# Attention scratch loads moved from the sync queue to the scalar engine's queue, and the relative-position window re-laid with heads innermost

A Trainium2 kernel in raw Bass, reviewed for correctness before it was run.

## The reference

~~~python
import numpy as np
import jax
import jax.numpy as jnp
def _softmax(x, axis=-1):
    return jax.nn.softmax(x, axis=axis)
def _gelu(x):
    return jax.nn.gelu(x, approximate=True)
def _silu(x):
    return jax.nn.silu(x)
def _sigmoid(x):
    return jax.nn.sigmoid(x)
def _layernorm(x, axis=-1, eps=1e-05):
    m = jnp.mean(x, axis=axis, keepdims=True)
    v = jnp.var(x, axis=axis, keepdims=True)
    return (x - m) / jnp.sqrt(v + eps)
def _scatter_add(tgt, idx, src, axis=0):
    return tgt.at[idx].add(src)
def _segment_sum(src, seg, n):
    return jax.ops.segment_sum(src, seg, n)
kernel_name = 'mk_macaron_d1_jaxref_r8_4dd77e'
def setup_inputs(seed: int=0):
    np.random.seed(seed)
    _w = jnp.asarray
    def _L0_attn_setup():
        import jax, jax.numpy as jnp
        import numpy as np
        from math import sqrt
        HEADS = 16
        MODEL_DIM = 128
        DIM_PER_HEAD = MODEL_DIM // HEADS
        MAX_REL_POS = 32
        ROPE_BASE = 10000.0
        NEG_INF = -1e+18
        def _rope_cos_sin(seq_len, dim):
            inv_freq = 1.0 / ROPE_BASE ** (jnp.arange(0, dim, 2, dtype=jnp.float32) / dim)
            t = jnp.arange(seq_len, dtype=jnp.float32)
            ang = jnp.outer(t, inv_freq)
            return (jnp.cos(ang), jnp.sin(ang))
        def _apply_rotary_interleave(x, cos, sin):
            B, H, L, D = x.shape
            x_ = x.reshape(B, H, L, D // 2, 2)
            xe, xo = (x_[..., 0], x_[..., 1])
            c = cos[None, None, :, :]
            s = sin[None, None, :, :]
            oe = xe * c - xo * s
            oo = xe * s + xo * c
            return jnp.stack([oe, oo], axis=-1).reshape(B, H, L, D)
        key = jax.random.key(seed)
        ks = jax.random.split(key, 6)
        B, L = (2, 128)
        scale = 0.02
        x = jax.random.normal(ks[0], (B, L, MODEL_DIM), dtype=jnp.float32)
        w_q = jax.random.normal(ks[1], (MODEL_DIM, MODEL_DIM), dtype=jnp.float32) * scale
        w_k = jax.random.normal(ks[2], (MODEL_DIM, MODEL_DIM), dtype=jnp.float32) * scale
        w_v = jax.random.normal(ks[3], (MODEL_DIM, MODEL_DIM), dtype=jnp.float32) * scale
        w_o = jax.random.normal(ks[4], (MODEL_DIM, MODEL_DIM), dtype=jnp.float32) * scale
        rel_emb = jax.random.normal(ks[5], (2 * MAX_REL_POS + 1, DIM_PER_HEAD), dtype=jnp.float32) * scale
        return {'x': x, 'w_q': w_q, 'w_k': w_k, 'w_v': w_v, 'w_o': w_o, 'rel_emb': rel_emb}
    _L0_attn_in = _L0_attn_setup()
    def _L0_ffn_setup():
        import jax, jax.numpy as jnp
        import numpy as np
        NUM_EXPERTS = 8
        HIDDEN = 128
        FFN = 512
        BATCH = 2
        SEQ = 256
        key = jax.random.key(seed)
        k_x, k_g, k_u, k_d = jax.random.split(key, 4)
        scale_in = 1.0 / np.sqrt(HIDDEN)
        scale_mid = 1.0 / np.sqrt(FFN)
        return {'hidden_states': jax.random.normal(k_x, (BATCH, SEQ, HIDDEN), dtype=jnp.float32), 'Wg': jax.random.normal(k_g, (NUM_EXPERTS, HIDDEN, FFN), dtype=jnp.float32) * scale_in, 'Wu': jax.random.normal(k_u, (NUM_EXPERTS, HIDDEN, FFN), dtype=jnp.float32) * scale_in, 'Wd': jax.random.normal(k_d, (NUM_EXPERTS, FFN, HIDDEN), dtype=jnp.float32) * scale_mid}
    _L0_ffn_in = _L0_ffn_setup()
    _d = {'L0_attn_x': _L0_attn_in['x'], 'L0_attn_w_q': _L0_attn_in['w_q'], 'L0_attn_w_k': _L0_attn_in['w_k'], 'L0_attn_w_v': _L0_attn_in['w_v'], 'L0_attn_w_o': _L0_attn_in['w_o'], 'L0_attn_rel_emb': _L0_attn_in['rel_emb'], 'L0_ffn_Wg': _L0_ffn_in['Wg'], 'L0_ffn_Wu': _L0_ffn_in['Wu'], 'L0_ffn_Wd': _L0_ffn_in['Wd']}
    _x0 = _d['L0_attn_x']
    _d['L0_attn_x'] = jax.random.normal(jax.random.fold_in(jax.random.key(seed), 1), (8, 512, 128), dtype=_x0.dtype)
    del _x0
    return _d
def reference(L0_attn_x, L0_attn_w_q, L0_attn_w_k, L0_attn_w_v, L0_attn_w_o, L0_attn_rel_emb, L0_ffn_Wg, L0_ffn_Wu, L0_ffn_Wd):
    def _L0_attn_ref(x, w_q, w_k, w_v, w_o, rel_emb):
        import jax, jax.numpy as jnp
        import numpy as np
        from math import sqrt
        HEADS = 16
        MODEL_DIM = 128
        DIM_PER_HEAD = MODEL_DIM // HEADS
        MAX_REL_POS = 32
        ROPE_BASE = 10000.0
        NEG_INF = -1e+18
        def _rope_cos_sin(seq_len, dim):
            inv_freq = 1.0 / ROPE_BASE ** (jnp.arange(0, dim, 2, dtype=jnp.float32) / dim)
            t = jnp.arange(seq_len, dtype=jnp.float32)
            ang = jnp.outer(t, inv_freq)
            return (jnp.cos(ang), jnp.sin(ang))
        def _apply_rotary_interleave(x, cos, sin):
            B, H, L, D = x.shape
            x_ = x.reshape(B, H, L, D // 2, 2)
            xe, xo = (x_[..., 0], x_[..., 1])
            c = cos[None, None, :, :]
            s = sin[None, None, :, :]
            oe = xe * c - xo * s
            oo = xe * s + xo * c
            return jnp.stack([oe, oo], axis=-1).reshape(B, H, L, D)
        B, L, _ = x.shape
        def shape(t):
            return t.reshape(B, L, HEADS, DIM_PER_HEAD).transpose(0, 2, 1, 3)
        q = shape(x @ w_q.T)
        k = shape(x @ w_k.T)
        v = shape(x @ w_v.T)
        cos, sin = _rope_cos_sin(L, DIM_PER_HEAD)
        q = _apply_rotary_interleave(q, cos, sin)
        k = _apply_rotary_interleave(k, cos, sin)
        q = q / sqrt(DIM_PER_HEAD)
        scores = jnp.einsum('bhqd,bhkd->bhqk', q, k)
        pos = jnp.arange(L)
        rel_idx = jnp.clip(pos[None, :] - pos[:, None], -MAX_REL_POS, MAX_REL_POS) + MAX_REL_POS
        rel = rel_emb[rel_idx]
        scores = scores + jnp.einsum('bhqd,qkd->bhqk', q, rel)
        causal = jnp.tril(jnp.ones((L, L), dtype=bool))
        scores = jnp.where(causal[None, None], scores, NEG_INF)
        attn = jax.nn.softmax(scores, axis=-1)
        ctx = jnp.einsum('bhqk,bhkd->bhqd', attn, v)
        ctx = ctx + jnp.einsum('bhqk,qkd->bhqd', attn, rel)
        out = ctx.transpose(0, 2, 1, 3).reshape(B, L, MODEL_DIM) @ w_o.T
        return out
    def _L0_ffn_ref(hidden_states, Wg, Wu, Wd):
        import jax, jax.numpy as jnp
        import numpy as np
        NUM_EXPERTS = 8
        HIDDEN = 128
        FFN = 512
        BATCH = 2
        SEQ = 256
        B, S, H = hidden_states.shape
        x = hidden_states.reshape(-1, H)
        def expert_step(acc, w):
            wg, wu, wd = w
            h = jax.nn.silu(x @ wg) * (x @ wu)
            return (acc + h @ wd, None)
        acc, _ = jax.lax.scan(expert_step, jnp.zeros_like(x), (Wg, Wu, Wd))
        return acc.reshape(B, S, H)
    x = L0_attn_x
    x = x + 0.5 * _L0_ffn_ref(_layernorm(x, axis=-1), L0_ffn_Wg, L0_ffn_Wu, L0_ffn_Wd)
    x = x + _L0_attn_ref(_layernorm(x, axis=-1), L0_attn_w_q, L0_attn_w_k, L0_attn_w_v, L0_attn_w_o, L0_attn_rel_emb)
    x = x + 0.5 * _L0_ffn_ref(_layernorm(x, axis=-1), L0_ffn_Wg, L0_ffn_Wu, L0_ffn_Wd)
    return x
_drawn_inputs = setup_inputs
def setup_inputs(seed=0):
    import zlib
    import numpy as np
    out = dict(_drawn_inputs(seed))
    spreads = {}
    factors = {'L0_attn_w_q': 8.0,
     'L0_attn_w_k': 8.0,
     'L0_attn_w_v': 8.0,
     'L0_attn_w_o': 8.0,
     'L0_attn_rel_emb': 8.0}
    for name, (base, spread) in spreads.items():
        noise = np.random.default_rng([zlib.crc32(name.encode()), seed]).standard_normal(out[name].shape)
        drawn = base * np.exp(spread * noise) if base else spread * noise
        out[name] = jnp.asarray(drawn.astype(out[name].dtype))
    for name, factor in factors.items():
        out[name] = (out[name] * factor).astype(out[name].dtype)
    return out
~~~

## The kernel before

This version passed the check below.

Parts that the change does not touch are left out, as marked.

~~~python
import concourse.bass as bass
from concourse import mybir
from collections import defaultdict
from contextlib import ExitStack
import math
def macaron_kernel(nc, x_d, wg_d, wu_d, wd_d, watt_d, wo_d, rel_g_d, rel_g0_d, rel_c_d, rel_c0_d,
                   rel_k0_d, rel_v0_d, cos_d, sin_d, window_d, ident_d, lanes_d, rows_d, out_d):
    F32 = mybir.dt.float32
    F32R = mybir.dt.float32r
    F16 = mybir.dt.float16
    BF16 = mybir.dt.bfloat16
    ALU = mybir.AluOpType
    ACT = mybir.ActivationFunctionType
    AX = mybir.AxisListType
    P = 128
    B, L, D = x_d.shape
    E, _, F = wg_d.shape
    FC = F // P
    CH = E * FC
    NT = L // P
    H = 16
    DH = D // H
    R = 32
    HQ = 4
    HG = H // HQ
    W = P + R
    TILE = P * W
    NQ = HG * NT
    QSCALE = -float(DH) ** -0.5
    EPS = 1e-5
    HI, LO = 0, 1
    HB = 3
    XB = 5
    WB = 3
    VB = 3
    TB = 6
    PB = 4
    EB = 2
    SCALE = 2.0 ** 14
    VS = 3
    SPLITS = 5
    RELP = 9
    WQ, WQS, WK, WKS, WV = range(5)
    PASSES = (("A", 0), ("A", 1), ("A", 2), ("A", 3), ("B", 0), ("A", 4), ("B", 1), ("A", 5), ("B", 2),
              ("A", 6), ("B", 3), ("A", 7), ("B", 4), ("B", 5), ("B", 6), ("B", 7))
    NP = len(PASSES)
    PASS_OF = {what: p for p, what in enumerate(PASSES)}
    PART = 3 * CH
    UNITS_FROM, UNITS_TO = 146, 1406
    HEADS = (4, 2, 1, 1)
    TASKS = [(g, i, a) for g in range(HG) for i in range(NT) for a in range(0, HQ, HEADS[i])]
    NK = len(TASKS)
    GK = NK // HG
# ... lines 54 to 69 left out
    LATE = 4.5
    LANDS = {"PE": 0.35, "ACT": 0.35, "DVE": 0.35, "POOL": 0.35, "SP": 2.6}
# ... lines 72 to 81 left out
    PARTS = {"split_hi": 3, "split_lo": 3, "project": 4, "rotate": 4, "qk_hi": 2, "qk_lo": 2, "qk_store": 2}
# ... lines 83 to 162 left out
            at = end + 15 + 8 * i
            step("ACT", act_wide(L), at, "qk_hi", (t, i), ("rotate", (t, 2 * i + 1)))
            step("POOL", 1.25, at, "qk_lo", (t, i), ("qk_hi", (t, i)))
            step("SP", 1.3, at, "qk_store", (t, i), ("qk_lo", (t, i)),
                 (("load_q", "load_k")[i], HG * (t + 1 - VB) - 1 if t >= VB else None), lands=4.5)
    for t in range(B):
        for g in range(HG):
            gg = HG * t + g
            first = due[GK * gg]
            step("SP", 0.3, first - 28, "load_q", gg, ("qk_store", (t, 0)), ("qrel", back(gg, 2)),
                 ("q_pad", NT * (gg - 1) - 1 if gg >= 2 else None), lands=LATE + 1)
            step("SP", 0.3, first - 14, "load_k", gg, ("qk_store", (t, 1)),
                 ("scores", GK * (gg - 1) - 1 if gg >= 2 else None), lands=LATE + 1)
            step("PE", 0.45, first - 22, "qrel", gg, ("load_q", gg))
            step("ACT", act_wide(L), first - 21, "qrel_copy", gg, ("qrel", gg), ("qrel_store", back(gg, 1)))
            step("SP", 0.5, first - 20, "qrel_store", gg, ("qrel_copy", gg),
                 ("load_window", NT * (gg - 1) - 1 if gg >= 2 else None), lands=LATE)
            for i in range(NT):
                quad = NT * gg + i
                begin = due[first_of(quad)]
                step("SP", 0.47, max(begin - 13, first - 13), "load_window", quad, ("qrel_store", gg),
                     ("prepare_lo", 5), ("near", last_of(quad - WB) if quad >= WB else None), lands=LATE)
                step("POOL", 1.0, begin - 6, "q_pad", quad, ("load_q", gg),
                     ("scores", last_of(quad - 2) if quad >= 2 else None))
                step("PE", 0.2 + 0.11 * (i + 1), due[last_of(quad)] + 8, "values", quad, ("values", back(quad, 1)),
                     ("p_turn", last_of(quad)), ("v_split", SPLITS * (t + 1) - 1), ("scale", gg - 1 if i == 0 and gg else None))
                step("SP", 0.5, due[last_of(quad)] + 5, "load_band", quad, ("store_band", last_of(quad)),
                     ("store_band", last_of(quad) - 1 if i else None), ("band_turn", back(gg, 1)),
                     ("load_band", back(quad, 1)), lands=LATE)
            at = due[last_of(NT * gg + NT - 1)] + 12
            step("SP", 1.4, at, "band_turn", gg, ("load_band", NT * gg + NT - 1), ("band_values", back(gg, 1)), lands=LATE)
            step("PE", 0.47, at, "band_values", gg, ("band_turn", gg), ("values", NT * gg))
            step("DVE", 0.1, at - 8, "recip", gg, ("exp", GK * (gg + 1) - 1), ("recip_wide", back(gg, 2)))
            step("POOL", 1.0, at - 7, "recip_wide", gg, ("recip", gg), ("outproj", back(gg, 1)))
            step("PE", 0.44, at - 4, "recip_turned", gg, ("recip_wide", gg))
            step("ACT", act_wide(L), at - 4, "recip_copy", gg, ("recip_turned", gg), ("outproj", back(gg, 1)))
            step("DVE", wide(L), at, "scale", gg, ("recip_copy", gg), ("band_values", gg), ("values", NT * gg + NT - 1))
            step("PE", 0.9, at, "outproj", gg, ("scale", gg))
            step("DVE", wide(L), at, "attention_sum", gg, ("outproj", gg))
        for k in range(NK * t, NK * (t + 1)):
            g, i, a = TASKS[k % NK]
            quad, columns = quad_of(k), HEADS[i] * (i + 1) * P
            step("PE", 0.01 * HEADS[i] + columns / 2350, due[k], "scores", k, ("q_pad", quad),
                 ("load_k", quad // NT), done_with(back(k, 2)))
            step("DVE", wide(HEADS[i] * (P if i == 0 else W)), due[k] + 0.5, "near", k, ("scores", k),
                 ("load_window", quad))
            step("DVE", wide(columns), due[k] + 0.7, "largest", k, ("near", k))
            step("ACT", HEADS[i] * 0.235 + columns / 1200, due[k] + 1, "exp", k, ("largest", k),
                 ("p_lent", lent_before(k, EB) if lent(k) else None))
            step("ACT", act_wide(columns), due[k] + 1.5, "p_hi", k, ("exp", k), ("store_band", back(k, PB)),
                 ("p_turn", back(k, PB)))
            if lent(k):
                step("POOL", 0.04 + columns / 475, due[k] + 2, "p_lent", k, ("p_hi", k))
            else:
                step("DVE", wide(columns), due[k] + 2, "p_lo", k, ("p_hi", k))
            step("SP", 1.3 if columns == L else 1.05, due[k] + 2, "p_turn", k, lower(k),
                 ("values", quad_of(k - TB) if k >= TB else None), ("split_lo", (E - 1, 2)), lands=LATE)
            step("SP", 1.2 if HEADS[i] == 2 else 0.62, due[k] + 2.5, "store_band", k, lower(k),
                 ("load_band", back(quad, 2 * NT)), lands=LATE)
    for p, (kind, t) in enumerate(PASSES):
        if p > 0 and kind == "A":
            layer_norm(PART * (p - 1) + 48, ("ln1", t), ("load_x", t), ("gate", CH * (p - 1) + 14))
        if kind == "B":
            layer_norm(PART * (p - 1) + 48, ("ln3", t), ("attention_sum", HG * (t + 1) - 1))
    BANKS = 6
    TAKES = {"gate": ("bank", "gated"), "up": ("bank", "product"), "scores": ("bank", "done_with"), "qrel": ("bank", "qrel_copy"), "recip_turned": ("bank", "recip_copy"),
# ... lines 229 to 231 left out
    GIVES = defaultdict(list)
# ... lines 233 to 287 left out
    LN = {arg: m + 1 for m, arg in enumerate(arg for name, arg in order if name == "ln_stats")}
# ... lines 289 to 294 left out
    zwin_h = nc.dram_tensor("rel_window_scratch", [2 * NQ * TILE], F32, kind="Internal")
    pwin_h = nc.dram_tensor("prob_window_scratch", [2 * NQ * 2 * TILE], F16, kind="Internal")
    q_h = nc.dram_tensor("q_scratch", [VB * 4 * P * L], F32, kind="Internal")
    k_h = nc.dram_tensor("k_scratch", [VB * 4 * P * L], F32, kind="Internal")
    zwin_t, pwin_t, q_t, k_t = (h.ap().tensor for h in (zwin_h, pwin_h, q_h, k_h))
    ctx = ExitStack()
    with ctx:
        def sb(name, shape, dt=F32):
            return ctx.enter_context(nc.sbuf_tensor(name, shape, dt))
        def pb(name, shape):
            return ctx.enter_context(nc.psum_tensor(name, shape, F32))
        def sem(name):
            return ctx.enter_context(nc.semaphore(name))
# ... lines 308 to 318 left out
        hid_lo = sb("hid_lo", [P, 2, L], F32R)
        cos_s = sb("cos_s", [P, L])
        sin_s = sb("sin_s", [P, L])
        rope = sb("rope", [P, 2, L])
        qq = sb("qq", [P, 2, L], F32R)
        kk = sb("kk", [P, 2, L], F32R)
        q_pad = sb("q_pad", [P, 2, HQ, P], F32R)
        v_s = sb("v_s", [P, NT * H, DH])
        values = sb("values", [P, 2, NT, HQ, HG, VS, DH], BF16)
        rel_win = sb("rel_win", [P, WB, HQ, W])
        g_s = sb("g_s", [P, NT, R * HQ])
        bands = sb("bands", [P, NT, 2, HQ, R], F16)
        probs = sb("probs", [P, PB, 2 * L], F16)
        probs_t = sb("probs_t", [P, TB, L])
        band_t = sb("band_t", [P, NT, 2, P], F16)
        ctx_s = sb("ctx_s", [P, L])
        negmax = sb("negmax", [P, 2 * NQ])
        shifted = sb("negmax_shifted", [P, 2 * NQ])
        denom = sb("denom", [P, 2, NT, HQ])
# ... lines 338 to 350 left out
        rstd = sb("rstd", [P, NT])
        shift = sb("shift", [P, NT])
        minus_half = sb("minus_half", [P, NT])
        eps = sb("eps", [P, NT])
        settled = sb("settled", [P, 1])
        stage = [probs_t[:, 3 * i:3 * i + 3, :].rearrange("p a b -> p (a b)") for i in range(2)]
        consts = rel_win[:, 0:2, :, :].rearrange("p a b c -> p (a b c)")
        raw_att, raw_rel = consts[:, 0:5 * P], consts[:, 5 * P:9 * P]
        raw_c = raw_rel[:, 2 * P:3 * P].rearrange("p (a s d) -> p a s d", a=HQ, d=DH)
        window = rel_win[:, 2, :, :].rearrange("p a c -> p (a c)")
        acc = pb("acc", [P, L])
        work = [pb(f"work{i}", [P, L]) for i in range(BANKS)]
        ctx_p = pb("ctx_p", [P, L])
        s_wgate = [sem(f"expert_gate_loaded{i}") for i in range(2)]
        s_wup = [sem(f"expert_up_loaded{i}") for i in range(2)]
        s_wdown = [sem(f"expert_down_loaded{i}") for i in range(2)]
        s_ident = sem("ident_loaded")
        s_warm = sem("array_kept_going")
        s_wsplit_hi = sem("expert_hi")
# ... lines 370 to 465 left out
        def feeds(name, t):
            p = PASS_OF["A", t] + 2 if name == "ln2" else PASS_OF["A" if name == "ln1" else "B", t]
            return p, p % 2
        def wait(eng, semaphore, value):
            if value > 0:
                eng.wait_ge(semaphore, value)
        block = ctx.enter_context(nc.Block())
        @block.sync
        def _(sp):
            def load_expert(e):
                dst = stage[e % 2]
                sp.dma_start(dst[:, 0:F], wg_d[e]).then_inc(s_wgate[e % 2], 16)
                sp.dma_start(dst[:, F:2 * F], wu_d[e]).then_inc(s_wup[e % 2], 16)
                sp.dma_start(dst[:, 2 * F:3 * F].rearrange("p (c d) -> p c d", c=FC),
                             wd_d[e].rearrange("(c p) d -> p c d", p=P)).then_inc(s_wdown[e % 2], 16)
# ... lines 481 to 492 left out
            for name, arg in order:
                if name == "constants":
                    for dst, src in constants[7 * arg:7 * arg + 7]:
                        sp.dma_start(dst, src).then_inc(s_const, 16)
                if name == "fill":
                    sp.wait_ge(s_const, 16 * 13)
                    sp.wait_ge(s_half, 1)
                    if arg < 4:
                        sp.dma_start(bass.AP(zwin_t, arg // 2 * NQ * TILE + arg % 2 * NT // 2 * HQ * W,
                                             [[NQ * W, P], [HQ * W, NT // 2], [1, HQ * W]]),
                                     window[:, None, :].to_broadcast([P, NT // 2, HQ * W])).then_inc(s_fill, 16)
                    else:
                        sp.dma_start(bass.AP(pwin_t, (arg - 4) * NQ * 2 * TILE, [[W, P], [TILE, 2 * HQ], [1, R]]),
                                     bands[:, 0, :, :, :].rearrange("p h a r -> p (h a) r")).then_inc(s_fill, 16)
                if name == "load_expert":
                    sp.wait_ge(s_wsplit_hi, 3 * (arg - 1))
# ... lines 509 to 511 left out
                if name == "qk_store":
                    t, i = arg
                    sp.wait_ge(s_qkhi, 2 * t + i + 1)
                    sp.wait_ge(s_qklo, 2 * t + i + 1)
                    if t >= VB:
                        sp.wait_ge((s_qld, s_kld)[i][1], 16 * (HG // 2) * (t + 1 - VB))
                    base = t % VB * 4 * P * L
                    for copy in range(2):
                        sp.dma_start(bass.AP((q_t, k_t)[i], base + copy * (1 + i) * P * L,
                                             [[L, P], [(2 - i) * P * L, 2], [1, L]]),
                                     rope[:, :, :]).then_inc(s_qst[i], 16)
                if name in ("load_q", "load_k"):
                    i = int(name == "load_k")
                    t, g = arg // HG, arg % HG
                    sp.wait_ge(s_qst[i], 32 * (t + 1))
                    if arg >= 2 and i == 0:
                        sp.wait_ge(s_g, arg - 1)
                        sp.wait_ge(s_qp, NT * (arg - 1))
                    if arg >= 2 and i == 1:
                        sp.wait_ge(s_sc, GK * (arg - 1))
                    dst, loaded = ((qq, s_qld), (kk, s_kld))[i]
                    sp.dma_start(dst[:, arg % 2, :].bitcast(F32),
                                 bass.AP((q_t, k_t)[i], t % VB * 4 * P * L + g * L,
                                         [[HG * L, HQ], [H * L, 4 * DH], [1, L]])).then_inc(loaded[arg % 2], 16)
                if name == "qrel_store":
                    if arg == 0:
                        sp.wait_ge(s_fill, 16 * 6)
                    sp.wait_ge(s_gev, arg + 1)
                    if arg >= 2:
                        for quad in range(NT * (arg - 1) - WB, NT * (arg - 1)):
                            sp.wait_ge(s_win[quad % WB], 16 * (quad // WB + 1))
                    sp.dma_start(bass.AP(zwin_t, arg % 2 * NQ * TILE + 1, [[NQ * W + 1, P], [W, NQ], [1, R]]),
                                 g_s[:, :, :].rearrange("p i (a r) -> p (i a) r", r=R)).then_inc(s_gst, 16)
                if name == "load_window":
                    gg, i = arg // NT, arg % NT
                    sp.wait_ge(s_gst, 16 * (gg + 1))
                    if arg >= WB:
                        sp.wait_ge(s_near, last_of(arg - WB) + 1)
                    elif arg < 2:
                        sp.wait_ge(s_att_lo, 1)
                        sp.wait_ge(s_relp, RELP)
                    sp.dma_start(rel_win[:, arg % WB, :, :].rearrange("p a c -> p (a c)"),
                                 bass.AP(zwin_t, gg % 2 * NQ * TILE + i * HQ * W, [[NQ * W, P], [1, HQ * W]])
                                 ).then_inc(s_win[arg % WB], 16)
                if name == "store_band":
                    quad, i, places, keys = task(arg)
                    n = len(places)
                    sp.wait_ge(*lower_part(arg))
                    if arg == 0:
                        sp.wait_ge(s_fill, 16 * 6)
                    if quad >= 2 * NT:
                        sp.wait_ge(s_bl[i], 16 * (quad // NT - 1))
                    heads = probs[:, arg % PB, 0:2 * n * keys].rearrange("p (h n k) -> p h n k", h=2, n=n)
                    lo = R if i == 0 else 0
                    near = heads[:, :, :, keys - W + lo:keys]
                    base = (quad % (2 * NT) * 2 * HQ + places[0]) * TILE + lo
                    if n == 2:
                        for part in (HI, LO):
                            sp.dma_start(bass.AP(pwin_t, base + part * HQ * TILE, [[W, P], [TILE, n], [1, W - lo]]),
                                         near[:, part, :, :]).then_inc(stored(arg)[0], 16)
                    else:
                        sp.dma_start(bass.AP(pwin_t, base, [[W, P], [HQ * TILE // n, 2 * n], [1, W - lo]]),
                                     near.rearrange("p h n k -> p (h n) k")).then_inc(stored(arg)[0], 16)
                if name == "p_turn":
                    quad, i, places, keys = task(arg)
                    blocks = 2 * len(places) * (i + 1)
                    sp.wait_ge(*lower_part(arg))
                    if arg >= TB:
                        sp.wait_ge(s_pv, quad_of(arg - TB) + 1)
                    else:
                        sp.wait_ge(s_wsplit_lo, 2 * E)
                        sp.wait_ge(s_wsplit_dlo, E)
                    sp.dma_start_transpose(turned_probs(arg)[:, 0:blocks, :],
                                           probs[:, arg % PB, 0:blocks * P]).then_inc(turned(arg)[0], 16)
                if name == "load_band":
                    gg, i = arg // NT, arg % NT
                    for k in range(first_of(arg), last_of(arg) + 1):
                        sp.wait_ge(*stored(k))
                    wait(sp, s_bt, 16 * gg)
                    sp.dma_start(bands[:, i, :, :, :].rearrange("p h a r -> p (h a) r"),
                                 bass.AP(pwin_t, arg % (2 * NT) * 2 * HQ * TILE + 1,
                                         [[W + 1, P], [TILE, 2 * HQ], [1, R]])).then_inc(s_bl[i], 16)
                if name == "band_turn":
                    for i in range(NT):
                        sp.wait_ge(s_bl[i], 16 * (arg + 1))
                    wait(sp, s_bv, arg)
                    sp.dma_start_transpose(band_t[:, :, :, :].rearrange("p i h q -> p (i h) q"),
                                           bands[:, :, :, :, :].rearrange("p i h a r -> p (i h a r)")
                                           ).then_inc(s_bt, 16)
                if name == "store":
                    sp.wait_ge(s_sum, PASS_OF["B", arg] + 1)
                    sp.dma_start(out_v[arg], x_s[arg % XB][:, :].rearrange("p (t d) -> p t d", t=NT)
                                 ).then_inc(s_out[arg % XB], 16)
                if name == "load_x":
                    wait(sp, s_out[arg % XB], 16 * (arg // XB))
                    load_x(arg)
            for t in range(B - XB, B):
                sp.wait_ge(s_out[t % XB], 16 * (t // XB + 1))
        @block.tensor
        def _(pe):
            def three(out, w_hi, w_lo, m_hi, m_lo, start=True, stop=True):
                pe.matmul(out, w_hi, m_hi, start=start, stop=False)
                pe.matmul(out, w_hi, m_lo, start=False, stop=False)
                return pe.matmul(out, w_lo, m_hi, start=False, stop=stop)
            def transposes(dst, src):
                for i in range(NT):
                    done = pe.transpose(dst[:, i * P:(i + 1) * P], src[:, i * P:(i + 1) * P], ident[:, :])
                return done
            def take_bank(name, arg):
                held = held_before[name, arg]
                if held is not None:
# ... lines 623 to 629 left out
                    if was == "scores" and lent(x):
                        quad, i, places, _ = task(x)
                        pe.wait_ge(s_exp, unit(quad, places[-1]) + 1)
                    if was == "qrel":
                        pe.wait_ge(s_gev, x + 1)
# ... lines 635 to 777 left out
        def _(act):
# ... lines 779 to 797 left out
            for name, arg in order:
# ... lines 799 to 803 left out
                if name == "hi":
                    act.wait_ge(s_hid, arg + 1)
                    wait(act, s_down, arg - 1)
                    act.mul(hid_hi[:, arg % 2, :], hid[:, arg % HB, :], 1.0).then_inc(s_hhi, 1)
                if name == "split_hi":
# ... lines 809 to 818 left out
                if name == "ln_hi":
                    p, i = feeds(*arg)
                    act.wait_ge(s_xnt, LN[arg] + 1)
                    wait(act, s_up, CH * (p - 1))
                    projected = sum(PASS_OF["A", t] + 2 <= p for t in range(B)) - int(arg[0] == "ln2")
                    wait(act, s_projv, projected)
                    wait(act, s_proj, 4 * projected)
                    act.copy(xt[i][:, HI, :], work[bank_of["ln_turned", arg]][:, :]).then_inc(s_xhi, 1)
                if name == "qk_hi":
# ... lines 828 to 830 left out
                if name == "qrel_copy":
                    act.wait_ge(s_g, arg + 1)
                    wait(act, s_gst, 16 * arg)
                    act.copy(g_s[:, :, :].rearrange("p h r -> p (h r)"),
                             work[bank_of["qrel", arg]][:, :]).then_inc(s_gev, 1)
                if name == "exp":
                    quad, i, places, keys = task(arg)
                    gg = quad // NT
                    act.wait_ge(s_max, arg + 1)
                    if arg % GK == 0:
                        wait(act, s_rc, gg - 1)
                    scores = work[bank_of["scores", arg]]
                    if lent(arg):
                        wait(act, s_plent, lents[arg] - EB)
                        act.wait_ge(s_shifted, lents[arg])
                    for n, a in enumerate(places):
# ... lines 847 to 851 left out
                if name == "p_hi":
                    quad, i, places, keys = task(arg)
                    cols = len(places) * keys
                    act.wait_ge(s_exp, unit(quad, places[-1]) + 1)
                    if arg >= PB:
                        act.wait_ge(*turned(arg - PB))
                        act.wait_ge(*stored(arg - PB))
                    if lent(arg):
                        act.mul(probs[:, arg % PB, 0:cols], exp_of(arg)[:, 0:cols], 1.0).then_inc(s_phi, 1)
                    else:
                        act.mul(probs[:, arg % PB, 0:cols], exp_of(arg)[:, 0:cols], SCALE).then_inc(s_phi, 1)
                if name == "recip_copy":
                    act.wait_ge(s_rdt, arg + 1)
                    act.copy(ctx_s[:, :], work[bank_of["recip_turned", arg]][:, :]).then_inc(s_rcc, 1)
        @block.vector
        def _(dve):
            def split_down(e):
                dve.wait_ge(s_wsplit_hi, 3 * e + 3)
                dve.tensor_tensor(wd[:, LO, e, :], stage[e % 2][:, 2 * F:3 * F],
                                  wd[:, HI, e, :].bitcast(F32), ALU.subtract).then_inc(s_wsplit_dlo, 1)
            def norm_stats(m, x):
# ... lines 873 to 880 left out
            def norm_shift(m):
                dve.wait_ge(s_rstd, m + 1)
                dve.scalar_tensor_tensor(out=shift[:, :], in0=moments[:, :, 0], scalar=-1.0, in1=rstd[:, :],
                                         op0=ALU.mult, op1=ALU.mult).then_inc(s_shift, 1)
            def norm_lo(m, dst, bank):
                dve.wait_ge(s_xhi, m + 1)
                dve.tensor_tensor(dst[:, LO, :], bank[:, :], dst[:, HI, :].bitcast(F32),
# ... lines 888 to 904 left out
            for name, arg in order:
# ... lines 906 to 917 left out
                if name == "prepare_lo" and arg == 0:
                    dve.wait_ge(s_const, 16 * 13)
                    dve.wait_ge(s_att_hi, 1)
                    dve.tensor_tensor(watt[:, LO, :, :].rearrange("p a b -> p (a b)"), raw_att,
                                      watt[:, HI, :, :].rearrange("p a b -> p (a b)").bitcast(F32),
                                      ALU.subtract).then_inc(s_att_lo, 1)
                if name == "prepare_lo" and arg == 1:
                    dve.tensor_tensor(raw_rel[:, 0:P], raw_rel[:, 0:P], raw_rel[:, P:2 * P],
# ... lines 926 to 940 left out
                if name == "prepare_lo" and arg == 4:
                    dve.wait_ge(s_relp, 6)
                    dve.tensor_copy(rel_c[:, :, 1:3, :], raw_c[:, :, 1:3, :]).then_inc(s_relp, 1)
                if name == "prepare_lo" and arg == 5:
                    dve.wait_ge(s_relp, 7)
                    dve.tensor_tensor(raw_c[:, :, 2, :], raw_c[:, :, 2, :], rel_c[:, :, 2, :],
                                      ALU.subtract).then_inc(s_relp, 1)
                    dve.wait_ge(s_relp, 8)
                    dve.tensor_copy(rel_c[:, :, 2, :], raw_c[:, :, 2, :]).then_inc(s_relp, 1)
                if name == "sum":
                    kind, t = PASSES[arg]
                    x = x_s[t % XB]
                    dve.wait_ge(s_ftok, arg + 1)
                    dve.tensor_tensor(x[:, :], work[bank_of["sum_turned", arg]][:, :], x[:, :],
                                      ALU.add).then_inc(s_sum, 1)
                if name == "ln_stats":
                    what, t = arg
# ... lines 958 to 961 left out
                    if what == "ln3":
                        dve.wait_ge(s_x2, HG * (t + 1))
                    norm_stats(LN[arg], x_s[t % XB])
                if name == "ln_shift":
# ... lines 966 to 968 left out
                if name == "rotate":
                    t, w = arg
                    a, b = rope[:, LO, :], rope[:, HI, :]
                    if w == 2:
                        dve.wait_ge(s_qst[0], 32 * (t + 1))
                    if w == 0:
                        wait(dve, s_qst[1], 32 * t)
                    dve.wait_ge(s_proj, 4 * t + w + 1)
                    dve.scalar_tensor_tensor(out=rope[:, (LO, HI)[w % 2], :], in0=work[bank_of["project", arg]][:, :],
# ... lines 978 to 981 left out
                    if w == 1:
                        dve.tensor_tensor(a, a, b, ALU.add).then_inc(s_rope, 1)
                    if w == 3:
                        dve.scalar_tensor_tensor(out=a, in0=a, scalar=rel_k0[:, 0:1], in1=b,
                                                 op0=ALU.add, op1=ALU.add).then_inc(s_rope, 1)
                if name == "v_add":
                    dve.wait_ge(s_projv, arg + 1)
                    wait(dve, s_vs, SPLITS * arg)
                    dve.tensor_tensor(v_s[:, :, :].rearrange("p (j h) d -> p j (h d)", j=NT),
                                      work[bank_of["project_v", arg]][:, :].rearrange("p (a b) -> p a b", a=NT),
                                      rel_v0[:, None, :].to_broadcast([P, NT, P]), ALU.add).then_inc(s_v, 1)
                if name in ("near", "largest"):
                    quad, i, places, keys = task(arg)
                    heads = work[bank_of["scores", arg]][:, 0:len(places) * keys].rearrange(
                        "p (n k) -> p n k", k=keys)
                if name == "near":
                    lo = R if i == 0 else 0
                    near = heads[:, :, i * P - R + lo:keys]
                    dve.wait_ge(s_sc, arg + 1)
                    if places[0] == 0:
                        dve.wait_ge(s_win[quad % WB], 16 * (quad // WB + 1))
                    dve.tensor_tensor(near, near, rel_win[:, quad % WB, places[0]:places[-1] + 1, lo:W],
                                      ALU.add).then_inc(s_near, 1)
                if name == "largest":
                    place = unit(quad, places[0]) % (2 * NQ)
                    dve.wait_ge(s_near, arg + 1)
                    dve.tensor_reduce(negmax[:, place:place + len(places)], heads, AX.X, ALU.min).then_inc(s_max, 1)
                    if lent(arg):
                        dve.wait_ge(s_max, arg + 1)
                        dve.tensor_scalar(shifted[:, place:place + len(places)], negmax[:, place:place + len(places)],
                                          math.log(SCALE), None, ALU.add).then_inc(s_shifted, 1)
                if name == "p_lo":
                    quad, i, places, keys = task(arg)
# ... lines 1015 to 1020 left out
                if name == "recip":
                    dve.wait_ge(s_exp, NQ * (arg + 1))
                    wait(dve, s_rw, arg - 1)
                    dve.reciprocal(rdenom[:, arg % 2, :, :], denom[:, arg % 2, :, :]).then_inc(s_rc, 1)
                if name == "scale":
# ... lines 1026 to 1028 left out
                if name == "attention_sum":
                    x = x_s[arg // HG % XB]
                    dve.wait_ge(s_o, arg + 1)
                    wait(dve, s_x2, arg)
                    dve.tensor_tensor(x[:, :], work[bank_of["outproj", arg]][:, :], x[:, :],
                                      ALU.add).then_inc(s_x2, 1)
        @block.gpsimd
        def _(pool):
# ... lines 1037 to 1041 left out
            def norm(m):
                pool.wait_ge(s_mom, m + 1)
                pool.tensor_tensor(var_eps[:, :], moments[:, :, 1], eps[:, :], ALU.add).then_inc(s_ve, 1)
                pool.wait_ge(s_ve, m + 1)
                pool.tensor_tensor(rstd[:, :], var_eps[:, :], minus_half[:, :], ALU.pow).then_inc(s_rstd, 1)
# ... lines 1047 to 1050 left out
            for name, arg in order:
# ... lines 1052 to 1070 left out
                if name == "recip_wide":
                    if arg == 0:
                        pool.wait_ge(s_carried, 2)
                    pool.wait_ge(s_rc, arg + 1)
                    wait(pool, s_o, arg)
                    pool.tensor_tensor(ctx_s[:, :].rearrange("p (n r) -> p n r", r=R),
                                       rdenom[:, arg % 2, :, :].rearrange("p i a -> p (i a)")[:, :, None].to_broadcast(
                                           [P, NQ, R]),
                                       carried[:, :, :].rearrange("p i a -> p (i a)")[:, :, None].to_broadcast(
                                           [P, NQ, R]), ALU.mult).then_inc(s_rw, 1)
                if name == "v_split":
                    t, i = arg // SPLITS, arg % SPLITS
                    part = parts(values[:, t % 2, :, :, :, i // 2, :])
                    pool.wait_ge(s_v, t + 1)
                    wait(pool, s_vs, arg)
                    if t >= 2:
                        pool.wait_ge(s_pv, NT * HG * (t - 1))
                    if i % 2 == 0:
                        pool.tensor_copy(part, v_s[:, :, :]).then_inc(s_vs, 1)
                    else:
                        pool.tensor_tensor(v_s[:, :, :], v_s[:, :, :], part, ALU.subtract).then_inc(s_vs, 1)
                if name == "q_pad":
                    gg, i = arg // NT, arg % NT
                    if i == 0:
                        pool.wait_ge(s_qld[gg % 2], 16 * (gg // 2 + 1))
                    if arg >= 2:
                        pool.wait_ge(s_sc, last_of(arg - 2) + 1)
                    shape = [P, HQ, P]
                    pool.tensor_tensor(q_pad[:, arg % 2, :, :],
                                       qq[:, gg % 2, i * P:(i + 1) * P].bitcast(F32)[:, None, :].to_broadcast(shape),
                                       rows[:, :, None].to_broadcast(shape), ALU.mult).then_inc(s_qp, 1)
_OUT = ((8, 512, 128), "float32")
def kernel(**inputs):
# ... lines 1104 to 1109 left out
    P, L, H, DH, R, HQ = 128, x.shape[1], 16, 8, 32, 4
    f32 = np.float32
    def dh_major(w):
        return np.asarray(w).reshape(H, DH, P).transpose(1, 0, 2)
    def swapped(w):
        return dh_major(w).reshape(DH // 2, 2, H, P)[:, ::-1].reshape(DH, H, P)
    watt = np.stack([np.asarray(m).reshape(P, P).T for m in (
        dh_major(inputs["L0_attn_w_q"]), swapped(inputs["L0_attn_w_q"]),
        dh_major(inputs["L0_attn_w_k"]), swapped(inputs["L0_attn_w_k"]), inputs["L0_attn_w_v"])], axis=1)
    rel_g, rel_g0 = np.zeros((HQ, 4, DH, HQ, R), rel.dtype), np.zeros((HQ, 4, DH, HQ, R), rel.dtype)
    for a in range(HQ):
        rel_g[a, :, :, a, :] = rel[1:R + 1].T
        rel_g0[a, :, :, a, :] = rel[0][:, None]
    rel_c, rel_c0 = np.zeros((HQ, R, HQ, 4, DH), rel.dtype), np.zeros((HQ, R, HQ, 4, DH), rel.dtype)
    for a in range(HQ):
        rel_c[a, :, a, 0:3, :] = rel[1:R + 1][:, None, :]
        rel_c0[a, :, a, 0:3, :] = rel[0]
    w_o = np.asarray(inputs["L0_attn_w_o"])
    wo = np.zeros((HQ, 4, DH, 4, P), w_o.dtype)
    wo[:, 0:3] = w_o.T.reshape(HQ, 4, DH, P).transpose(0, 2, 1, 3)[:, None]
    inv_freq = 1.0 / 10000.0 ** (np.arange(0, DH, 2, dtype=f32) / DH)
    angle = np.outer(inv_freq.astype(f32), np.arange(L, dtype=f32)).astype(f32)
    cos = np.repeat(np.cos(angle.astype(np.float64)), 2, axis=0)
    sin = np.repeat(np.sin(angle.astype(np.float64)), 2, axis=0) * np.tile([-1.0, 1.0], DH // 2)[:, None]
    i, w = np.arange(P)[:, None], np.arange(P + R)[None, :]
    window = np.tile(np.where(w > i + R, 1e30, 0.0), (1, HQ))
    lanes = np.tile(np.repeat([[0.0, 1.0], [1.0, -1.0], [0.0, 1.0], [1.0, -1.0]], DH, axis=0), (HQ, 1))
    rows = np.repeat(np.eye(HQ), R, axis=0)
    arrays = {
        "x": x, "wg": inputs["L0_ffn_Wg"], "wu": inputs["L0_ffn_Wu"], "wd": inputs["L0_ffn_Wd"],
        "watt": watt.reshape(P, -1), "wo": wo.reshape(P, -1),
        "rel_g": rel_g.reshape(P, P), "rel_g0": rel_g0.reshape(P, P),
        "rel_c": rel_c.reshape(P, -1), "rel_c0": rel_c0.reshape(P, -1),
        "rel_k0": np.repeat(rel[0], H)[:, None], "rel_v0": np.tile(rel[0], (P, H)),
        "cos": np.repeat(cos, H, axis=0).astype(f32), "sin": np.repeat(sin, H, axis=0).astype(f32),
# ... lines 1145 to 1149 left out
    for name, a in arrays.items():
        a = np.ascontiguousarray(a)
        given[f"in_{name}"] = a
        args.append(nc.dram_tensor(f"in_{name}", a.shape, mybir.dt.from_np(a.dtype), kind="ExternalInput").ap())
    args.append(nc.dram_tensor("out", _OUT[0], mybir.dt.float32, kind="ExternalOutput").ap())
# ... lines 1155 to 1157 left out
~~~

## The change

The sync queue carries nearly all of the attention traffic, so the loads of q, k, the relative window and the probability band are now issued from the scalar engine, which leaves sync with the stores and the transposing DMAs. The relative-position window is stored as (column, head) instead of (head, column). Each query row of `qrel_store` then writes one run of `R * HQ` floats per block instead of `HQ` runs of `R`. The host tables `rel_g`, `rel_g0` and `window` and the `near` add follow the new layout, and the schedule's cost figures are adjusted to match.

~~~diff
--- before.py
+++ after.py
@@ -168,26 +168,26 @@
     for t in range(B):
         for g in range(HG):
             gg = HG * t + g
             first = due[GK * gg]
-            step("SP", 0.3, first - 28, "load_q", gg, ("qk_store", (t, 0)), ("qrel", back(gg, 2)),
+            step("ACT", 0.2, first - 28, "load_q", gg, ("qk_store", (t, 0)), ("qrel", back(gg, 2)),
                  ("q_pad", NT * (gg - 1) - 1 if gg >= 2 else None), lands=LATE + 1)
-            step("SP", 0.3, first - 14, "load_k", gg, ("qk_store", (t, 1)),
+            step("ACT", 0.2, first - 14, "load_k", gg, ("qk_store", (t, 1)),
                  ("scores", GK * (gg - 1) - 1 if gg >= 2 else None), lands=LATE + 1)
             step("PE", 0.45, first - 22, "qrel", gg, ("load_q", gg))
             step("ACT", act_wide(L), first - 21, "qrel_copy", gg, ("qrel", gg), ("qrel_store", back(gg, 1)))
             step("SP", 0.5, first - 20, "qrel_store", gg, ("qrel_copy", gg),
                  ("load_window", NT * (gg - 1) - 1 if gg >= 2 else None), lands=LATE)
             for i in range(NT):
                 quad = NT * gg + i
                 begin = due[first_of(quad)]
-                step("SP", 0.47, max(begin - 13, first - 13), "load_window", quad, ("qrel_store", gg),
+                step("ACT", 0.2, max(begin - 13, first - 13), "load_window", quad, ("qrel_store", gg),
                      ("prepare_lo", 5), ("near", last_of(quad - WB) if quad >= WB else None), lands=LATE)
                 step("POOL", 1.0, begin - 6, "q_pad", quad, ("load_q", gg),
                      ("scores", last_of(quad - 2) if quad >= 2 else None))
                 step("PE", 0.2 + 0.11 * (i + 1), due[last_of(quad)] + 8, "values", quad, ("values", back(quad, 1)),
                      ("p_turn", last_of(quad)), ("v_split", SPLITS * (t + 1) - 1), ("scale", gg - 1 if i == 0 and gg else None))
-                step("SP", 0.5, due[last_of(quad)] + 5, "load_band", quad, ("store_band", last_of(quad)),
+                step("ACT", 0.2, due[last_of(quad)] + 5, "load_band", quad, ("store_band", last_of(quad)),
                      ("store_band", last_of(quad) - 1 if i else None), ("band_turn", back(gg, 1)),
                      ("load_band", back(quad, 1)), lands=LATE)
             at = due[last_of(NT * gg + NT - 1)] + 12
             step("SP", 1.4, at, "band_turn", gg, ("load_band", NT * gg + NT - 1), ("band_values", back(gg, 1)), lands=LATE)
@@ -203,9 +203,9 @@
             g, i, a = TASKS[k % NK]
             quad, columns = quad_of(k), HEADS[i] * (i + 1) * P
             step("PE", 0.01 * HEADS[i] + columns / 2350, due[k], "scores", k, ("q_pad", quad),
                  ("load_k", quad // NT), done_with(back(k, 2)))
-            step("DVE", wide(HEADS[i] * (P if i == 0 else W)), due[k] + 0.5, "near", k, ("scores", k),
+            step("DVE", 0.05 + HEADS[i] * (P if i == 0 else W) / 555, due[k] + 0.5, "near", k, ("scores", k),
                  ("load_window", quad))
             step("DVE", wide(columns), due[k] + 0.7, "largest", k, ("near", k))
             step("ACT", HEADS[i] * 0.235 + columns / 1200, due[k] + 1, "exp", k, ("largest", k),
                  ("p_lent", lent_before(k, EB) if lent(k) else None))
@@ -214,9 +214,9 @@
             if lent(k):
                 step("POOL", 0.04 + columns / 475, due[k] + 2, "p_lent", k, ("p_hi", k))
             else:
                 step("DVE", wide(columns), due[k] + 2, "p_lo", k, ("p_hi", k))
-            step("SP", 1.3 if columns == L else 1.05, due[k] + 2, "p_turn", k, lower(k),
+            step("SP", 1.7 if columns == L else 1.45, due[k] + 2, "p_turn", k, lower(k),
                  ("values", quad_of(k - TB) if k >= TB else None), ("split_lo", (E - 1, 2)), lands=LATE)
             step("SP", 1.2 if HEADS[i] == 2 else 0.62, due[k] + 2.5, "store_band", k, lower(k),
                  ("load_band", back(quad, 2 * NT)), lands=LATE)
     for p, (kind, t) in enumerate(PASSES):
@@ -324,9 +324,9 @@
         kk = sb("kk", [P, 2, L], F32R)
         q_pad = sb("q_pad", [P, 2, HQ, P], F32R)
         v_s = sb("v_s", [P, NT * H, DH])
         values = sb("values", [P, 2, NT, HQ, HG, VS, DH], BF16)
-        rel_win = sb("rel_win", [P, WB, HQ, W])
+        rel_win = sb("rel_win", [P, WB, W, HQ])
         g_s = sb("g_s", [P, NT, R * HQ])
         bands = sb("bands", [P, NT, 2, HQ, R], F16)
         probs = sb("probs", [P, PB, 2 * L], F16)
         probs_t = sb("probs_t", [P, TB, L])
@@ -356,9 +356,9 @@
         stage = [probs_t[:, 3 * i:3 * i + 3, :].rearrange("p a b -> p (a b)") for i in range(2)]
         consts = rel_win[:, 0:2, :, :].rearrange("p a b c -> p (a b c)")
         raw_att, raw_rel = consts[:, 0:5 * P], consts[:, 5 * P:9 * P]
         raw_c = raw_rel[:, 2 * P:3 * P].rearrange("p (a s d) -> p a s d", a=HQ, d=DH)
-        window = rel_win[:, 2, :, :].rearrange("p a c -> p (a c)")
+        window = rel_win[:, 2, :, :].rearrange("p c a -> p (c a)")
         acc = pb("acc", [P, L])
         work = [pb(f"work{i}", [P, L]) for i in range(BANKS)]
         ctx_p = pb("ctx_p", [P, L])
         s_wgate = [sem(f"expert_gate_loaded{i}") for i in range(2)]
@@ -519,41 +519,18 @@
                     for copy in range(2):
                         sp.dma_start(bass.AP((q_t, k_t)[i], base + copy * (1 + i) * P * L,
                                              [[L, P], [(2 - i) * P * L, 2], [1, L]]),
                                      rope[:, :, :]).then_inc(s_qst[i], 16)
-                if name in ("load_q", "load_k"):
-                    i = int(name == "load_k")
-                    t, g = arg // HG, arg % HG
-                    sp.wait_ge(s_qst[i], 32 * (t + 1))
-                    if arg >= 2 and i == 0:
-                        sp.wait_ge(s_g, arg - 1)
-                        sp.wait_ge(s_qp, NT * (arg - 1))
-                    if arg >= 2 and i == 1:
-                        sp.wait_ge(s_sc, GK * (arg - 1))
-                    dst, loaded = ((qq, s_qld), (kk, s_kld))[i]
-                    sp.dma_start(dst[:, arg % 2, :].bitcast(F32),
-                                 bass.AP((q_t, k_t)[i], t % VB * 4 * P * L + g * L,
-                                         [[HG * L, HQ], [H * L, 4 * DH], [1, L]])).then_inc(loaded[arg % 2], 16)
                 if name == "qrel_store":
                     if arg == 0:
                         sp.wait_ge(s_fill, 16 * 6)
                     sp.wait_ge(s_gev, arg + 1)
                     if arg >= 2:
                         for quad in range(NT * (arg - 1) - WB, NT * (arg - 1)):
                             sp.wait_ge(s_win[quad % WB], 16 * (quad // WB + 1))
-                    sp.dma_start(bass.AP(zwin_t, arg % 2 * NQ * TILE + 1, [[NQ * W + 1, P], [W, NQ], [1, R]]),
-                                 g_s[:, :, :].rearrange("p i (a r) -> p (i a) r", r=R)).then_inc(s_gst, 16)
-                if name == "load_window":
-                    gg, i = arg // NT, arg % NT
-                    sp.wait_ge(s_gst, 16 * (gg + 1))
-                    if arg >= WB:
-                        sp.wait_ge(s_near, last_of(arg - WB) + 1)
-                    elif arg < 2:
-                        sp.wait_ge(s_att_lo, 1)
-                        sp.wait_ge(s_relp, RELP)
-                    sp.dma_start(rel_win[:, arg % WB, :, :].rearrange("p a c -> p (a c)"),
-                                 bass.AP(zwin_t, gg % 2 * NQ * TILE + i * HQ * W, [[NQ * W, P], [1, HQ * W]])
-                                 ).then_inc(s_win[arg % WB], 16)
+                    sp.dma_start(bass.AP(zwin_t, arg % 2 * NQ * TILE + HQ,
+                                         [[(NT * W + 1) * HQ, P], [W * HQ, NT], [1, R * HQ]]), g_s[:, :, :]
+                                 ).then_inc(s_gst, 16)
                 if name == "store_band":
                     quad, i, places, keys = task(arg)
                     n = len(places)
                     sp.wait_ge(*lower_part(arg))
@@ -582,16 +559,8 @@
                         sp.wait_ge(s_wsplit_lo, 2 * E)
                         sp.wait_ge(s_wsplit_dlo, E)
                     sp.dma_start_transpose(turned_probs(arg)[:, 0:blocks, :],
                                            probs[:, arg % PB, 0:blocks * P]).then_inc(turned(arg)[0], 16)
-                if name == "load_band":
-                    gg, i = arg // NT, arg % NT
-                    for k in range(first_of(arg), last_of(arg) + 1):
-                        sp.wait_ge(*stored(k))
-                    wait(sp, s_bt, 16 * gg)
-                    sp.dma_start(bands[:, i, :, :, :].rearrange("p h a r -> p (h a) r"),
-                                 bass.AP(pwin_t, arg % (2 * NT) * 2 * HQ * TILE + 1,
-                                         [[W + 1, P], [TILE, 2 * HQ], [1, R]])).then_inc(s_bl[i], 16)
                 if name == "band_turn":
                     for i in range(NT):
                         sp.wait_ge(s_bl[i], 16 * (arg + 1))
                     wait(sp, s_bv, arg)
@@ -859,8 +828,40 @@
                     if lent(arg):
                         act.mul(probs[:, arg % PB, 0:cols], exp_of(arg)[:, 0:cols], 1.0).then_inc(s_phi, 1)
                     else:
                         act.mul(probs[:, arg % PB, 0:cols], exp_of(arg)[:, 0:cols], SCALE).then_inc(s_phi, 1)
+                if name in ("load_q", "load_k"):
+                    i = int(name == "load_k")
+                    t, g = arg // HG, arg % HG
+                    act.wait_ge(s_qst[i], 32 * (t + 1))
+                    if arg >= 2 and i == 0:
+                        act.wait_ge(s_g, arg - 1)
+                        act.wait_ge(s_qp, NT * (arg - 1))
+                    if arg >= 2 and i == 1:
+                        act.wait_ge(s_sc, GK * (arg - 1))
+                    dst, loaded = ((qq, s_qld), (kk, s_kld))[i]
+                    act.dma_start(dst[:, arg % 2, :].bitcast(F32),
+                                 bass.AP((q_t, k_t)[i], t % VB * 4 * P * L + g * L,
+                                         [[HG * L, HQ], [H * L, 4 * DH], [1, L]])).then_inc(loaded[arg % 2], 16)
+                if name == "load_window":
+                    gg, i = arg // NT, arg % NT
+                    act.wait_ge(s_gst, 16 * (gg + 1))
+                    if arg >= WB:
+                        act.wait_ge(s_near, last_of(arg - WB) + 1)
+                    elif arg < 2:
+                        act.wait_ge(s_att_lo, 1)
+                        act.wait_ge(s_relp, RELP)
+                    act.dma_start(rel_win[:, arg % WB, :, :].rearrange("p c a -> p (c a)"),
+                                 bass.AP(zwin_t, gg % 2 * NQ * TILE + i * HQ * W, [[NQ * W, P], [1, HQ * W]])
+                                 ).then_inc(s_win[arg % WB], 16)
+                if name == "load_band":
+                    gg, i = arg // NT, arg % NT
+                    for k in range(first_of(arg), last_of(arg) + 1):
+                        act.wait_ge(*stored(k))
+                    wait(act, s_bt, 16 * gg)
+                    act.dma_start(bands[:, i, :, :, :].rearrange("p h a r -> p (h a) r"),
+                                 bass.AP(pwin_t, arg % (2 * NT) * 2 * HQ * TILE + 1,
+                                         [[W + 1, P], [TILE, 2 * HQ], [1, R]])).then_inc(s_bl[i], 16)
                 if name == "recip_copy":
                     act.wait_ge(s_rdt, arg + 1)
                     act.copy(ctx_s[:, :], work[bank_of["recip_turned", arg]][:, :]).then_inc(s_rcc, 1)
         @block.vector
@@ -999,10 +1000,10 @@
                     near = heads[:, :, i * P - R + lo:keys]
                     dve.wait_ge(s_sc, arg + 1)
                     if places[0] == 0:
                         dve.wait_ge(s_win[quad % WB], 16 * (quad // WB + 1))
-                    dve.tensor_tensor(near, near, rel_win[:, quad % WB, places[0]:places[-1] + 1, lo:W],
-                                      ALU.add).then_inc(s_near, 1)
+                    dve.tensor_tensor(near, near, rel_win[:, quad % WB, lo:W, places[0]:places[-1] + 1].rearrange(
+                        "p c a -> p a c"), ALU.add).then_inc(s_near, 1)
                 if name == "largest":
                     place = unit(quad, places[0]) % (2 * NQ)
                     dve.wait_ge(s_near, arg + 1)
                     dve.tensor_reduce(negmax[:, place:place + len(places)], heads, AX.X, ALU.min).then_inc(s_max, 1)
@@ -1115,12 +1116,12 @@
         return dh_major(w).reshape(DH // 2, 2, H, P)[:, ::-1].reshape(DH, H, P)
     watt = np.stack([np.asarray(m).reshape(P, P).T for m in (
         dh_major(inputs["L0_attn_w_q"]), swapped(inputs["L0_attn_w_q"]),
         dh_major(inputs["L0_attn_w_k"]), swapped(inputs["L0_attn_w_k"]), inputs["L0_attn_w_v"])], axis=1)
-    rel_g, rel_g0 = np.zeros((HQ, 4, DH, HQ, R), rel.dtype), np.zeros((HQ, 4, DH, HQ, R), rel.dtype)
+    rel_g, rel_g0 = np.zeros((HQ, 4, DH, R, HQ), rel.dtype), np.zeros((HQ, 4, DH, R, HQ), rel.dtype)
     for a in range(HQ):
-        rel_g[a, :, :, a, :] = rel[1:R + 1].T
-        rel_g0[a, :, :, a, :] = rel[0][:, None]
+        rel_g[a, :, :, :, a] = rel[1:R + 1].T
+        rel_g0[a, :, :, :, a] = rel[0][:, None]
     rel_c, rel_c0 = np.zeros((HQ, R, HQ, 4, DH), rel.dtype), np.zeros((HQ, R, HQ, 4, DH), rel.dtype)
     for a in range(HQ):
         rel_c[a, :, a, 0:3, :] = rel[1:R + 1][:, None, :]
         rel_c0[a, :, a, 0:3, :] = rel[0]
@@ -1131,9 +1132,9 @@
     angle = np.outer(inv_freq.astype(f32), np.arange(L, dtype=f32)).astype(f32)
     cos = np.repeat(np.cos(angle.astype(np.float64)), 2, axis=0)
     sin = np.repeat(np.sin(angle.astype(np.float64)), 2, axis=0) * np.tile([-1.0, 1.0], DH // 2)[:, None]
     i, w = np.arange(P)[:, None], np.arange(P + R)[None, :]
-    window = np.tile(np.where(w > i + R, 1e30, 0.0), (1, HQ))
+    window = np.repeat(np.where(w > i + R, 1e30, 0.0), HQ, axis=1)
     lanes = np.tile(np.repeat([[0.0, 1.0], [1.0, -1.0], [0.0, 1.0], [1.0, -1.0]], DH, axis=0), (HQ, 1))
     rows = np.repeat(np.eye(HQ), R, axis=0)
     arrays = {
         "x": x, "wg": inputs["L0_ffn_Wg"], "wu": inputs["L0_ffn_Wu"], "wd": inputs["L0_ffn_Wd"],
~~~

## The check

The check is the build for the chip, then a run in the instruction-level simulator with its race detector on. The run must end, and the outputs must be finite and agree with the reference within bounds. The ways it can end:

A. it passes
B. a data race: two accesses to the same memory (SBUF, PSUM or DRAM) that nothing orders, a PSUM bank conflict among them
C. a semaphore race: a wait that different increments can meet, or an increment or clear that is not ordered with a wait and can change what the wait sees
D. deadlock or hang: instructions wait on each other for ever, whether the build finds the cycle, the simulator stops, or the run times out
E. NaN or inf turns up in an output or on the way
F. wrong values: finite, but they differ from the reference by more than the check allows
G. a read of memory that was never written or still holds another tile's data, or an access out of bounds
H. the build refuses the kernel: no space, an operand or instruction that the hardware rules do not allow, or a check of the builder such as low-precision accumulation
I. the chip stops the program with an error

## The review, before the run

**Window layout (highest risk for values).** `rel_g` is now (HQ,4,DH) × (R,HQ), so a `g_s` row holds `r*4+a`. The only visible preparation is elementwise (`raw_rel[:, 0:P]` minus `raw_rel[:, P:2 * P]`), so free-dimension order does not matter there.
- The store writes to `4 + p*2564 + i*640 + (r*4+a)`. This is row p (pitch 2560), block i, column p+1+r, head a, the same diagonal as before.
- Its largest offset is 4 + 127·2564 + 3·640 + 127 = 327679. One half is `NQ*TILE` = 327680, so it stays in bounds. Runs do not overlap, since 2047 < 2564.
- `load_window` reads 640 contiguous floats at pitch 2560 into `"p c a -> p (c a)"`.
- The mask uses `np.repeat(..., HQ, axis=1)`, which is also (c,a), and the fill geometry is unchanged.
- `near` reads `lo:W` by places and permutes to `p a c`. Shapes are 4×128 for i=0, 2×160 for i=1 and 1×160 after that, and they match the PSUM slice. One operand is in PSUM and one in SBUF at a 16-byte step. That is slower but legal, and the new cost figure reflects it.
- `consts` is still 1280 columns. `rel_c` and `bands` keep their own (a,r) order.

**`rel_win` reuse.**
- `load_window` keeps `s_near >= last_of(arg - WB) + 1`.
- Slots 0 and 1 keep `s_att_lo` and `s_relp`.
- Slot 2 is read by the fills. `s_gst >= 16` comes from `qrel_store` 0, which waited for `s_fill` 96, so ACT inherits that order.

**Window scratch in DRAM.** `qrel_store` waits for the last three window loads of group gg-2. Four quads over three slots means the first quad shares its slot with the fourth, so it is covered. Read-after-write goes through `s_gst`.

**q/k scratch.** `load_q` waits `s_qst`, `s_g` and `s_qp`; `load_k` waits `s_qst` and `s_sc`. These match the declared dependencies. `qk_store` for t≥3 waits only on the odd-parity load semaphore. The even load of group 2 is ordered through ACT's earlier work on that group (`qrel_copy` for q, `exp` for k), then `qk_hi` and `s_qkhi`. With due times from 146 to 1406, t=0's attention ends near 304, while `qk_hi` (3,0) comes near 399. Later t values also leave room.

**Band path.** `load_band` waits every `stored(k)` of its quad and `s_bt`. The fill's read of `bands[:, 0]` precedes store 0, which waited `s_fill`. SP no longer waits `stored` itself. Scratch reuse is still ordered by `s_bl[i] >= 16 * (quad // NT - 1)`, because ACT's load followed the stores. `probs` reuse is held by `p_hi` waiting `stored(arg - PB)`.

**Semaphore counts.**
- `s_win` slots are separated by `s_near`.
- `s_qld` and `s_kld` parities are separated by `s_qp` and `s_sc`.
- `s_bl[i]` increments are separated by `band_turn`.
- Each of these has a single issuing queue, as before.

**Deadlock.** Every engine walks one global `order`. Each wait in the moved branches has a matching dependency in its step, directly or through a chain. ACT therefore waits only on work placed earlier. `exp` waiting `s_rc` has no declared dependency, but the required reciprocal is about one group (11 tasks) older.

**DMA rules.** ACT can issue plain hardware-generated DMAs. All transposes remain on SP. The Trainium skill, "DMA: Bandwidth & Descriptors", says a transpose beside ordinary DMAs needs no serialization. No moved DMA relies on queue order for completion.

**Numerics and names.** The same values are added in the same order. All helpers used in the ACT branches are in enclosing scope.

**Least trusted place.** The regenerated order: moving four step kinds to ACT can change bank assignment and interleaving, and the scheduler plus most of `take_bank` are not shown. The visible `take_bank` waits are keyed on the previous holder, which suits any order.

Chances: A 82%, B 6%, C 2%, D 4%, E 0.5%, F 3%, G 1%, H 1%, I 0.5%.

Forecast: A

## The result

The version passed the check. It also gave the right result on a Trainium2 chip.

## Which parts matter

Each of these was run through the same check:

- the change without its part at lines 523 to 555 (from `if name in ("load_q", "load_k"):`) of the kernel before: failed with a data race ("RaceCondition: Single-core race (core 0) / WRITE(qq) without proper synchronization with prior op WRITE(qq) that updates q_of_group_loaded0 to 16, but this WRITE only waited on q_of_group_loaded0 >= 0. Both are SDMA packets (numbered per (queue, engine) ring, over the whole run, in the order their producers registered them): prior is packets on HWDGE queue of SP (qSPDynamicHW) engines 0,1,2,3 (#49 on engine 0); current is packets on HWDGE queue of Activation (qActDynamicHW) engines 0,1,2,3 (#0 on engine 0): different DMA queues, and nothing but a waited ")
- the change without its part at lines 586 to 863 (from `if name == "load_band":`) of the kernel before: deadlocked ("DeadlockException: Deadlock detected! / simulate(): machine quiescent with 39 timeline(s) still parked — deadlock: /   core 0 I-135: parked on SemWait { wait: SyncWait { sync_type: semaphore, id: 153, ant_name: Some("qrel_copied"), wait_mode: sem_ge_imm, wait_value: Some(1), wait_reg: None }, receive_overhead_ns: 0 }")
- the change without its part at lines 1003 to 1135 (from `dve.tensor_tensor(near, near, rel_win[:, quad % WB, places[0]:places[-`) of the kernel before: was refused by the build ("IndexError: slice (Some(32), Some(160), None) for dimension 3 is out of range [0, 4] for [128, 3, 160, 4] /   line 1156, in kernel: macaron_kernel(nc, *args) /   line 867, in macaron_kernel: @block.vector")

## Why

The change is two independent edits, with cost figures adjusted to match: four loads change their issuing engine, and the relative-position window, in SBUF and in its DRAM scratch, swaps column and head.

**One issuer per load.** The diff removes the three branches that issue the four loads from the sync block and adds them to the scalar block with the same waits. Two runs show that both halves are needed.
- Without the part at lines 523 to 555, which also holds the new `qrel_store` addresses, sync still issues `load_q`, `load_k` and `load_window`, and ACT issues them too. The detector reports two writes of `qq`, the prior one on the queue of SP and the current one on the queue of Activation, with only "q_of_group_loaded0 >= 0" waited.
- Without the part at lines 586 to 863, nobody issues `load_q`, `load_k` or `load_window`. For group 0 the code order is `load_q`, `qrel` on PE, `qrel_copy` on ACT, `qrel_store` on SP. The load never happens, so the later steps starve. The message names a wait for "qrel_copied" >= 1, which fits `sp.wait_ge(s_gev, arg + 1)` at arg 0. It does not name the engine.

**Reuse across engines.** The moved loads do not rely on their former place in sync's program order.
- `qq`: `act.wait_ge(s_g, arg - 1)` and `act.wait_ge(s_qp, NT * (arg - 1))` cover both readers of group arg - 2.
- `kk`: `act.wait_ge(s_sc, GK * (arg - 1))` covers its scores.
- `rel_win`: `act.wait_ge(s_near, last_of(arg - WB) + 1)` covers the last add on that slot.
- Slot 2 also holds `window`, the source of the first four fills. Quad 2 waits only `s_gst`, but `qrel_store` 0 waited `s_fill` at 96 first, so the order reaches ACT through that store.
- `bands`: `wait(act, s_bt, 16 * gg)` follows the previous transpose.

**DRAM window.** For arg 2, `qrel_store` waits quads 1, 2 and 3: `s_win[1]` at 16, `s_win[2]` at 16 and `s_win[0]` at 32. The 32 includes quad 0, so all four loads of group 0 have landed before its half is overwritten.

**No cycle.** The waits of the moved branches follow the dependencies declared in their `step` calls. For example, `load_k` declares scores number `GK * (gg - 1) - 1` and waits for a count of `GK * (arg - 1)`. `load_band` is looser: it waits `stored(k)` for every task of its quad, while its `step` names at most the last two `store_band` steps. A declared dependency left out could let ACT block ahead of work that it feeds. That slip was not run.

**Layout.** `qrel_store` writes offset 4 + p·2564 + i·640 + (4r + a). Rows are 2560 apart, so each row moves one column of four heads and keeps the diagonal. The largest offset in a half is 327679, one below `NQ * TILE`. The host tables put heads innermost, `window` uses `np.repeat`, and `near` reads `lo:W` on the column dimension and permutes to `p a c`.

Without the part at lines 1003 to 1135 the build stops with "IndexError: slice (Some(32), Some(160), None) for dimension 3 is out of range [0, 4]". The start 32 is `lo` for i = 0.

**Not settled.** That last run stopped on the index, so it says nothing about the host tables alone. Leaving `rel_g` or `window` in the old order, or keeping the start offset at 1 instead of `HQ`, would misplace values within bounds. None of these was run. No single wait was removed in any run. Some scheduling code is left out above, so the safety of the regenerated order rests on the passing run.

## On a chip

The version also gave the right result on a Trainium2 chip, which closes the question of correctness for that run; no timing is shown, so whether the move saves time is open. The code shown keeps every transposing DMA on sync, and the Trainium skill, "DMA: Bandwidth & Descriptors", says that a transpose beside ordinary DMAs needs no serialization, so the loads now on a second queue add no known hazard of that kind.

## The review in hindsight

The forecast was right. Two comparisons decided it: each wait in the moved branches was set against the dependency declared in its `step`, and the new `qrel_store` addresses were worked out to 327679 against 327680. The review also followed the fill order for slot 2 through `s_gst`, where sync had earlier waited `s_fill` itself.

Two closures rest on schedule estimates rather than on a direct wait or a declared dependency. One is the even-parity load before `qk_store`, argued from about 304 against about 399. The other is `exp` waiting `s_rc` without a declared dependency. Both lines predate the change, and the passing run covers the order that this build produced. A different set of cost figures would need the same check again.

The place named as least trusted, the regenerated order and its bank assignment, was a fair choice, since the cost figures feed it and part of that code is left out above. It held.

## What to carry to other kernels

When a DMA moves to another engine's queue, check that the old issue is gone and the new one exists: the runs show a write race when both queues issue it and a deadlock when none does. Then check that every order the old engine supplied by its own earlier waits now reaches the new engine through a semaphore, and that nothing left on the old engine leaned on the waits that moved away. Neither a shared queue nor a second one orders a later DMA behind an earlier DMA's writes; a waited completion semaphore, directly or through a chain, does. When two dimensions of a buffer are swapped, follow writer, reader and source tables together; the build caught a stale slice here because its bounds no longer fit the dimension.
